# A change to a kernel

A Trainium2 kernel in raw Bass. Each change is traced through the code before it is run; then its result is given, and at the end why.

## The inputs

From the reference program:

~~~python
kernel_name = 'mk_recurrent_d2_jaxref_r8_7746d0'
~~~

The reference program's inputs, by name, type and shape:

~~~text
L0_attn_x: float32 [16, 256, 128]
L0_attn_Wq: float32 [128, 128]
L0_attn_bq: float32 [128]
L0_attn_Wk: float32 [128, 128]
L0_attn_bk: float32 [128]
L0_attn_Wv: float32 [128, 128]
L0_attn_bv: float32 [128]
L0_attn_Wo: float32 [128, 128]
L0_attn_bo: float32 [128]
L0_attn_rel_bias: float32 [16, 257]
L0_ffn_W1: float32 [8, 128, 512]
L0_ffn_b1: float32 [8, 512]
L0_ffn_W2: float32 [8, 512, 128]
L0_ffn_b2: float32 [8, 128]
L0_ffn_gate_W: float32 [128, 8]
L0_ffn_shared_W: float32 [128, 128]
L0_ffn_shared_b: float32 [128]
L0_ffn_gamma: float32 [128]
L0_ffn_beta: float32 [128]
L1_attn_norm_weight: float32 [128]
L1_attn_w_qkv: float32 [384, 128]
L1_attn_temperature: float32 [8, 1, 1]
L1_attn_w_out: float32 [128, 128]
L1_ffn_rW1: float32 [128, 256]
L1_ffn_rb1: float32 [256]
L1_ffn_rW2: float32 [256, 4]
L1_ffn_rb2: float32 [4]
L1_ffn_We1: float32 [4, 128, 512]
L1_ffn_be1: float32 [4, 512]
L1_ffn_We2: float32 [4, 512, 128]
L1_ffn_be2: float32 [4, 128]
~~~

## The kernel

This version passes the check below. Parts that the changes do not touch are left out, as marked.

~~~python
import concourse.bass as bass
from concourse import mybir
from contextlib import ExitStack
NB, S, D = 16, 256, 128
P = 128
T = NB * S // P
H0, DK = 16, 8
MAXREL = 128
NREL = 2 * MAXREL + 1
E0, E1, HID = 8, 4, 512
HC = HID // P
# ... lines 12 to 17 stand in the diff
TOK = NB * S
EROWS = 4
NOWHERE = 1e6
def tiles_for(experts):
    n = (TOK * TOPK - experts) // TS + experts
    return -(-n // NWB) * NWB
NJ0, NJ1 = tiles_for(E0), tiles_for(E1)
# ... lines 25 to 28 left out
TERMS = sum(n for _, _, n in RUNS)
STK = (TERMS + 1) * DK
STORES = 2 * len(RUNS)
HALF = P // 2
BW = S + P
# ... lines 34 to 37 left out
QSCALE = float(DK) ** -0.5
OFF = -1e30
class Steps:
    def __init__(self, eng, sem):
        self.eng, self.sem, self.base, self.k, self.it, self.per = eng, sem, 0, 0, None, 0
    def did(self, ins):
        self.k += 1
        return ins.then_inc(self.sem, 1)
    def sync(self):
        at = self.base + self.k
        self.eng.wait_ge(self.sem, at if self.it is None else self.it * self.per + at)
# ... lines 49 to 56 left out
def staged(eng, stages):
    head = 2 * -(-max(lag for _, lag in stages) // 2)
# ... lines 59 to 64 left out
    with eng.Fori(0, (NB - head) // 2) as it:
        for v in range(2):
            for stage, lag in stages:
                at = head + v - lag
                stage(it * 2 + at, at % 2, it + at // 2)
    for i in range(NB, NB + max(lag for _, lag in stages)):
        peeled(i)
def some(ap, at, n):
    return ap[:, at:at + n] if isinstance(at, int) else ap[:, bass.ds(at, n)]
def one(ap, at):
    return ap[:, at, :] if isinstance(at, int) else ap[:, bass.ds(at, 1), :].rearrange("p o d -> p (o d)")
def over(ap, n):
    return bass.AP(tensor=ap.tensor, offset=ap.offset, ap=list(ap.ap) + [[0, n]])
def mid(ap, n):
    a = list(ap.ap)
    return bass.AP(tensor=ap.tensor, offset=ap.offset, ap=[a[0], [0, n]] + a[1:])
def build(nc, x, wpack, vectors, shb, relb, wcat0, wcat1, out):
    fp32, bf16, i32, u32 = mybir.dt.float32, mybir.dt.bfloat16, mybir.dt.int32, mybir.dt.uint32
    ALU, ACT, AX = mybir.AluOpType, mybir.ActivationFunctionType, mybir.AxisListType
    ext_dram = nc.dram_tensor("ext_dram", [2, H0, EXT], fp32, kind="Internal").ap()
# ... lines 85 to 87 left out
    ctx = ExitStack()
    with ctx:
        def sb(name, shape, dt=fp32):
            return ctx.enter_context(nc.sbuf_tensor(name, shape, dt))
        def sem(name):
            return ctx.enter_context(nc.semaphore(name))
# ... lines 94 to 102 left out
        biasT = sb("biasT", [P, H0, BW])
        biasA = sb("biasA", [P, H0, BW], bf16)
        packed = sb("packed", [P, WPACK])
        at = 0
        parts = []
        for n in PACK:
            parts.append(packed[:, at:at + n])
            at += n
# ... lines 111 to 117 left out
        ext_sb = sb("ext_sb", [H0, EXT])
        extr_sb = sb("extr_sb", [H0, EXT])
# ... lines 120 to 122 left out
        identb = sb("identb", [P, P], bf16)
# ... lines 124 to 153 left out
        work = sb("work", [P, 13312])
        def carve():
            at = [0]
            def take(n, dt=fp32):
                words = n if dt == fp32 else n // 2
                a = work[:, at[0]:at[0] + words]
                at[0] += words
                assert at[0] <= 13312, at
                return a if dt == fp32 else a.bitcast(dt)
# ... lines 163 to 180 stand in the diff
        wb = [take(WROW) for _ in range(NWB)]
        xg = [take(2 * XW).rearrange("p (s w) -> p s w", s=2) for _ in range(2)]
        hb = [take(HC * TS).rearrange("p (c s) -> p c s", c=HC) for _ in range(2)]
        yb = [take(2 * D).rearrange("p (s d) -> p s d", s=2) for _ in range(2)]
        yid = [take(2).bitcast(i32) for _ in range(NWB)]
        yw = [take(2) for _ in range(NWB)]
        take = carve()
        cc = [take(D) for _ in range(2)]
        uu = take(NB * D).rearrange("p (b o) -> p b o", b=NB)
        pr = [take(2 * D) for _ in range(2)]
        x2 = [take(2 * D).rearrange("p (j d) -> p j d", j=2) for _ in range(2)]
        x2T = [take(2 * P) for _ in range(2)]
        nsq = take(2 * NB).rearrange("p (b k) -> p b k", b=NB)
        rin = take(2 * NB).rearrange("p (b k) -> p b k", b=NB)
        nt1, nt2 = take(2 * NB), take(2 * NB)
        gk = [take(D) for _ in range(2)]
        gm = [take(D) for _ in range(2)]
        at1 = [take(D) for _ in range(2)]
        an = [take(D) for _ in range(2)]
        ms = [take(D) for _ in range(2)]
        ps_ = [take(D) for _ in range(2)]
# ... lines 202 to 215 stand in the diff
        block = ctx.enter_context(nc.Block())
        def phase_sems(phase, l, names):
            return {n: sem(f"{phase}{l}_{n}") for n in names}
        PRE = ["xs", "xs_saved", "T", "xT", "gs", "lg"]
        pre = [phase_sems("pre", 0, PRE + ["sh", "shg", "qkv", "qkf", "v", "split", "pieces", "stored0", "stored1"]),
               phase_sems("pre", 1, PRE + ["rh1", "rhs"])]
        ROU = ["lgx", "exped", "A", "cum", "routed", "scattered"]
# ... lines 223 to 228 left out
        s_out, s_x2 = sem("out_stored"), sem("x_back")
        A0 = phase_sems("attend", 0, ["init", "stk00", "stk01", "stk10", "stk11", "v_sb", "A", "Ared", "mT", "nmT", "M0", "M1", "B", "S", "E", "PV", "oTs",
                                      "To", "on", "Tn", "onT", "wo", "s", "s2"])
        A1 = phase_sems("attend", 1, ["x2", "C", "Cs", "U", "pr", "nn", "nns",
                            "x2b", "T", "x2T", "G", "gk", "GT", "gm", "mx", "exp", "rs", "an", "M", "Ms", "Pm", "Ps", "F", "s"])
# ... lines 234 to 236 left out
        def _(sp):
# ... lines 238 to 241 left out
            for dst, src in ((packed[:, :], wpack), (vec[:, :], vectors.partition_broadcast(P)),
                             (shb_sb[:, :], shb.unsqueeze(0))):
                sp.dma_start(dst, src).then_inc(s_w, 16)
# ... lines 245 to 248 left out
            sp.dma_start(strip, bass.AP(tensor=ext_dram.tensor, offset=0, ap=[[1, P], [EXT, H0], [1, BW]])
# ... lines 250 to 258 left out
            with sp.Fori(0, NB // 2) as it:
                for u in range(2):
                    b = it * 2 + u
                    sp.wait_ge(pre[0]["pieces"], b + 1)
                    for i in range(2):
                        r = 0
                        for qp, kp, n in RUNS:
                            dst = stk_dram[i, bass.ds(b * D, D), r:r + n, :]
                            src = pieces[u][:, kp:kp + n, S:2 * S] if i else bass.AP(
                                tensor=pieces[u].tensor, offset=pieces[u].offset + qp * 2 * S,
                                ap=[list(pieces[u].ap)[0], [0, n], [1, S]])
                            sp.dma_start(dst, src).then_inc(pre[0][f"stored{u}"], 16)
                            r += n
            sp.dma_start(biasT[:, :, :], bass.AP(tensor=ext_dram.tensor, offset=H0 * EXT, ap=[[1, P], [EXT, H0], [1, BW]])
# ... lines 273 to 279 stand in the diff
                    rows = slice(e * HALF, e * HALF + STK)
                    ts = slice(g * 4, g * 4 + 4)
                    def src(i):
# ... lines 283 to 289 stand in the diff
                    sp.dma_start(qst[u][e * HALF + STK - 1:e * HALF + STK, g * 4:g * 4 + 4, :],
                                 nmaxT[g][e:H0 // 2:2, :]).then_inc(A0[f"M{g}"], 16)
            for b in range(2):
                for g in range(2):
                    load_stacks(b, b, g)
            store_empty(0)
            place_maxima(0, 0, 0)
            with sp.Fori(0, NB // 2 - 1) as it:
# ... lines 298 to 307 stand in the diff
            place_maxima(NB - 1, 1, 1)
            store_empty(1)
            for l, nj in enumerate((NJ0, NJ1)):
                m = moe[l]
                xgv = xg_dram[l].rearrange("(j s p) w -> j p s w", s=2, p=P)
                wcat = (wcat0, wcat1)[l]
                def load(j, v):
# ... lines 315 to 317 left out
                    src = xgv[j] if isinstance(j, int) else xgv[bass.ds(j, 1)].rearrange("o p s w -> p (o s) w")
                    sp.dma_start(xg[u], src).then_inc(m[f"xg{u}"], 16)
                    sp.wait_ge(m["y"], j + 1)
                    at = widx[0:1, j:j + 1] if isinstance(j, int) else widx[0:1, bass.ds(j, 1)]
                    row = sp.value_load(at, min_val=0, max_val=((E0, E1)[l] - 1) * P)
                    sp.dma_start(wb[v], wcat[bass.ds(row, P), :]).then_inc(m[f"W{v}"], 16)
# ... lines 324 to 330 stand in the diff
                sp.wait_ge(m["stored0"], 16 * nj)
                sp.wait_ge(m["stored1"], 16 * nj)
                yv = yg_dram[l][0:TOPK * TOK, :].rearrange("(k t p) d -> p k t d", k=TOPK, p=P)
                for q in range(4):
                    for k in range(TOPK):
                        sp.dma_start(yy[:, k, q * 8:q * 8 + 8, :], yv[:, k, q * 8:q * 8 + 8, :]).then_inc(com[l][f"g{q}"], 16)
# ... lines 337 to 342 left out
        def _(pool):
# ... lines 344 to 376 left out
            g.tensor_copy(identb[:, :], ident[:, :]).then_inc(s_c, 1)
            def save(l):
                m = pre[l]
                with pool.Fori(0, NB // 2) as it:
                    for u in range(2):
                        b = it * 2 + u
                        pool.wait_ge(m["xs"], b + 1)
                        g.tensor_copy(xn_sb[l][:, bass.ds(b * 2, 2), 0:D], xs[u][:, :, :]).then_inc(m["xs_saved"], 1)
            def route_and_scatter(l):
# ... lines 386 to 388 left out
                for k in range(TOPK):
                    st.did(g.tensor_scalar(xn_sb[l][:, :, D], tokf[:, :], float(k * TOK), None, ALU.add))
                    st.link(g.tensor_copy(xn_sb[l][:, :, D + 1], wk[k][:, :]))
                    for t in range(T):
                        g.indirect_dma_start(
                            out=xg_dram[l], out_offset=bass.IndirectOffsetOnAxis(ap=sloti[k][:, t:t + 1].bitcast(u32), axis=0),
                            in_=xn_sb[l][:, t, :], in_offset=None).then_inc(rou[l]["scattered"], 16)
                    pool.wait_ge(rou[l]["scattered"], 16 * T * (k + 1))
            def store_outputs(l, nj):
                m = moe[l]
                with pool.Fori(0, nj // NWB) as it:
                    for v in range(NWB):
                        j, u = it * NWB + v, v % 2
                        outputs = pool.to_reg(j + 5)
                        pool.wait_ge(m["ids"], 3 + v)
                        pool.wait_ge(m["y"], outputs)
                        for s_ in range(2):
                            g.indirect_dma_start(
                                out=yg_dram[l], out_offset=bass.IndirectOffsetOnAxis(ap=yid[v][:, s_:s_ + 1].bitcast(u32), axis=0),
                                in_=yb[u][:, s_, :], in_offset=None).then_inc(m[f"stored{u}"], 16)
# ... lines 409 to 416 stand in the diff
            route_and_scatter(1)
            store_outputs(1, NJ1)
        @block.tensor
        def _(pe):
            mm, tr = nc.tensor.matmul, nc.tensor.transpose
            pe.wait_ge(s_c, 10)
            pe.wait_ge(s_w, 16 * NW)
            def pre_pe(l):
                m = pre[l]
                def transposes(b, u, turn):
                    pe.wait_ge(m["xs"], b + 1)
                    pe.wait_ge(m["xT"], b + 1)
                    tr(bank[u][:, 0:P], xs[u][:, 0, :], ident[:, :])
                    tr(bank[u][:, P:2 * P], xs[u][:, 1, :], ident[:, :]).then_inc(m["T"], 1)
                def project(b, u, turn):
                    pe.wait_ge(m["xT"], b + 3)
                    pe.wait_ge(m["qkf"], b + 1)
                    for i in range(2):
                        last = mm(bank[6 + u][:, i * S:(i + 1) * S], wqk_sb[:, i * D:(i + 1) * D], xT[u][:, :],
                                  start=True, stop=True)
                    last.then_inc(m["qkv"], 1)
# ... lines 438 to 440 left out
                    for j in range(2):
                        mm(bank[2 + u][:, S + j * D:S + (j + 1) * D], xT[u][:, j * P:(j + 1) * P], wv_sb[:, :],
                           start=True, stop=True)
                        mm(bank[2 + u][:, j * E0:(j + 1) * E0], xT[u][:, j * P:(j + 1) * P], gate_sb[:, :],
                           start=True, stop=True)
                        o = bank[4 + u][:, j * D:(j + 1) * D]
                        mm(o, xT[u][:, j * P:(j + 1) * P], shw_sb[:, :], start=True, stop=False)
                        last = mm(o, ones[0:1, :], shb_sb[:, :], start=False, stop=True)
                    last.then_inc(m["gs"], 1)
                def router_hidden(b, u, turn):
                    pe.wait_ge(m["xT"], b + 3)
                    pe.wait_ge(m["rhs"], b + 1)
                    for c in range(2):
                        last = mm(bank[4 + u][:, c * S:(c + 1) * S], rw1_sb[:, c * P:(c + 1) * P], xT[u][:, :],
                                  start=True, stop=True)
                    last.then_inc(m["rh1"], 1)
                def router_logits(b, u, turn):
                    pe.wait_ge(m["rhs"], b + 3)
                    pe.wait_ge(m["lg"], b + 1)
                    for j in range(2):
                        for c in range(2):
                            last = mm(bank[2 + u][:, j * E1:(j + 1) * E1], rh[u][:, c, j * P:(j + 1) * P],
                                      rw2_sb[:, c, :], start=(c == 0), stop=(c == 1))
                    last.then_inc(m["gs"], 1)
# ... lines 465 to 467 left out
                    staged(pe, [(transposes, 1), (router_hidden, 2), (router_logits, 3)])
            def route_pe(l, ne):
                pe.wait_ge(rou[l]["A"], 1)
                pe.wait_ge(pre[l]["lg"], 2 + NB)
                mm(bank[0][:, 0:T * ne], below[:, :], rt[3][:, 0:T * ne], start=True, stop=True)
                mm(bank[1][:, 0:T * ne], ones[:, :], rt[3][:, 0:T * ne], start=True, stop=True).then_inc(rou[l]["cum"], 1)
# ... lines 474 to 518 stand in the diff
            def transpose_back(b):
                pe.wait_ge(a["on"], b * 2 + 2)
                for q in range(2):
                    last = tr(PX[:, q * P:(q + 1) * P], on[:, q, :], ident[:, :])
                last.then_inc(a["Tn"], 1)
            def project_out(b):
                pe.wait_ge(a["onT"], b + 1)
# ... lines 526 to 566 stand in the diff
            project_out(NB - 1)
            def experts(l, nj):
                m = moe[l]
                XT, HP, YP = bank[0:2], (bank[2:4], bank[4:6]), bank[6:8]
                def transposes(j, u, half):
                    pe.wait_ge(m[f"xg{u}"], half * 16 + 16)
                    pe.wait_ge(m["xT"], j + 1)
                    tr(XT[u][:, 0:P], xg[u][:, 0, 0:D], ident[:, :])
                    tr(XT[u][:, P:2 * P], xg[u][:, 1, 0:D], ident[:, :]).then_inc(m["T"], 1)
                def up(j, v, fourth):
# ... lines 577 to 580 left out
                    for c in range(HC):
                        last = mm(HP[u][c // 2][:, (c % 2) * TS:(c % 2 + 1) * TS], wb[v][:, c * P:(c + 1) * P], xT[u][:, :],
                                  start=True, stop=True)
                        if c % 2:
                            last.then_inc(m["up"], 1)
                def down(j, v):
# ... lines 587 to 589 left out
                    for s_ in range(2):
                        for c in range(HC):
                            last = mm(YP[u][:, s_ * D:(s_ + 1) * D], hb[u][:, c, s_ * P:(s_ + 1) * P],
                                      wb[v][:, HID + c * D:HID + (c + 1) * D], start=(c == 0), stop=(c == HC - 1))
                    last.then_inc(m["down"], 1)
# ... lines 595 to 616 left out
            a = A1
            pe.wait_ge(s_wf, 1)
            def gram(b, u, turn):
                pe.wait_ge(a["x2"], b + 1)
                pe.wait_ge(a["Cs"], b + 1)
                for j in range(2):
                    last = mm(bank[u][:, 0:D], x2[u][:, j, :], x2[u][:, j, :], start=(j == 0), stop=(j == 1))
                last.then_inc(a["C"], 1)
            def gram_times_weights(b, u, turn):
                pe.wait_ge(a["Cs"], b + 3)
                pe.wait_ge(a["pr"], b + 1)
                mm(bank[2 + u][:, 0:2 * D], cc[u], wqk1_sb[:, :], start=True, stop=True).then_inc(a["U"], 1)
            def norms(b, u, turn):
                pe.wait_ge(a["pr"], b + 3)
                pe.wait_ge(a["nns"], b + 1)
                for k in range(2):
                    last = mm(bank[4 + u][:, k:k + 1], pr[u][:, k * D:(k + 1) * D], ones[:, 0:1], start=True, stop=True)
                last.then_inc(a["nn"], 1)
            staged(pe, [(gram, 1), (gram_times_weights, 2), (norms, 3)])
            pe.wait_ge(a["nns"], NB + 2)
            def similarity(b, u, turn):
                pe.wait_ge(a["gk"], b + 1)
                mm(bank[2 + u][:, 0:D], wqk1_sb[:, D:2 * D], one(uu, b), start=True, stop=True).then_inc(a["G"], 1)
            def transpose_similarity(b, u, turn):
                pe.wait_ge(a["gk"], b + 3)
                pe.wait_ge(a["gm"], b + 1)
                tr(bank[4 + u][:, 0:P], gk[u], ident[:, :]).then_inc(a["GT"], 1)
            def weights_times_out(b, u, turn):
                pe.wait_ge(a["an"], b + 3)
                pe.wait_ge(a["Ms"], b + 1)
                mm(bank[6][:, 0:D], an[u], wo1_sb[:, :], start=True, stop=True).then_inc(a["M"], 1)
            def times_values(b, u, turn):
                pe.wait_ge(a["Ms"], b + 2)
                pe.wait_ge(a["Ps"], b + 1)
                mm(bank[1][:, 0:D], wv1_sb[:, :], ms[u], start=True, stop=True).then_inc(a["Pm"], 1)
            def transpose_rows(b, u, turn):
                pe.wait_ge(a["x2b"], b + 1)
                pe.wait_ge(a["x2T"], b + 2)
                tr(bank[0][:, 0:P], x2[u][:, 0, :], ident[:, :])
                tr(bank[0][:, P:2 * P], x2[u][:, 1, :], ident[:, :]).then_inc(a["T"], 1)
            def rows_times_all(b, u, turn):
# ... lines 658 to 660 left out
                for j in range(2):
                    last = mm(bank[7][:, j * D:(j + 1) * D], x2T[u][:, j * P:(j + 1) * P], ps_[u], start=True, stop=True)
                last.then_inc(a["F"], 1)
            staged(pe, [(similarity, 0), (transpose_similarity, 1), (weights_times_out, 3), (transpose_rows, 4),
                        (times_values, 4), (rows_times_all, 5)])
            experts(1, NJ1)
        @block.scalar
        def _(act):
            A = nc.scalar.activation
            act.sem_inc(pre[0]["xT"], 2)
# ... lines 671 to 678 stand in the diff
                act.sem_inc(A1[n], c)
            act.wait_ge(s_w, 16 * NW)
            A(et_c, temp_c, ACT.Exp).then_inc(s_act, 1)
            act.wait_ge(s_wf, 1)
            def pre_act(l):
                m = pre[l]
                def transposed(b, u, turn):
                    act.wait_ge(m["T"], b + 1)
                    act.wait_ge(m["gs"], b + 1)
                    A(xT[u][:, :], bank[u][:, 0:2 * P], ACT.Copy).then_inc(m["xT"], 1)
                def projected(b, u, turn):
                    act.wait_ge(m["qkv"], b + 1)
                    act.wait_ge(m["split"], b * 3 + 2)
                    A(qkf[u][:, 0:S], bank[6 + u][:, 0:S], ACT.Identity, scale=QSCALE, bias=bqs_c)
                    A(qkf[u][:, S:2 * S], bank[6 + u][:, S:2 * S], ACT.Identity, bias=bk_c).then_inc(m["qkf"], 1)
                    act.wait_ge(m["gs"], b + 3)
                    A(some(sh_sb, b * 2, 2), bank[4 + u][:, 0:2 * D].rearrange("p (j d) -> p j d", j=2), ACT.Copy
                      ).then_inc(m["sh"], 1)
                def hidden(b, u, turn):
                    act.wait_ge(m["rh1"], b + 3)
                    act.wait_ge(m["gs"], b + 1)
                    A(rh[u][:, 0, :], bank[4 + u][:, 0:S], ACT.Gelu, bias=rb1_sb[:, 0:1])
                    A(rh[u][:, 1, :], bank[4 + u][:, S:2 * S], ACT.Gelu, bias=rb1_sb[:, 1:2]).then_inc(m["rhs"], 1)
                if l == 0:
                    staged(act, [(transposed, 1), (projected, 2)])
                    act.wait_ge(s_strip, 16)
                    A(biasA[:, :, :], bass.AP(tensor=strip.tensor, offset=strip.offset + BW - 1,
                                              ap=[list(strip.ap)[0], [BW, H0], [-1, BW]]), ACT.Copy).then_inc(s_ba, 1)
                    act.wait_ge(m["sh"], NB + 2)
                    A(sh_sb, sh_sb, ACT.Gelu).then_inc(m["shg"], 1)
                else:
                    staged(act, [(hidden, 2)])
            def route_act(l, ne):
                act.wait_ge(rou[l]["lgx"], 1)
                A(rt[0][:, 0:T * ne], rt[0][:, 0:T * ne], ACT.Exp).then_inc(rou[l]["exped"], 1)
# ... lines 714 to 753 stand in the diff
            act.wait_ge(pre[0]["v"], NB + 2)
            fetch_values(0, 0)
            copy_maxima(0, 0)
            attend_act(0, 0, first=True)
            with act.Fori(0, NB // 2 - 1) as it:
                attend_act(it * 2 + 1, 1)
                attend_act(it * 2 + 2, 0)
            attend_act(NB - 1, 1, ahead=False)
            copy_group(NB - 1, 3)
            add_value_bias(NB - 1)
            def experts(l, nj):
                m = moe[l]
                with act.Fori(0, nj // NWB) as it:
                    for v in range(NWB):
# ... lines 768 to 770 left out
                        for c in range(HC):
# ... lines 772 to 774 left out
                            A(hb[u][:, c, :], bank[2 + 2 * u + c // 2][:, (c % 2) * TS:(c % 2 + 1) * TS], ACT.Gelu,
                              bias=wb[v][:, bc:bc + 1]).then_inc(m["gelu"], 1)
            def silus(l):
                for q in range(4):
                    act.wait_ge(com[l]["z"], q + 1)
                    A(yy[:, 0, q * 8:q * 8 + 8, :], yy[:, 0, q * 8:q * 8 + 8, :], ACT.Silu).then_inc(com[l]["silu"], 1)
            experts(0, NJ0)
            act.wait_ge(com[0]["stats"], 1)
            for t in range(8, T):
                ins = A(yy[:, 0, t, :], yy[:, 0, t, :], ACT.Identity, scale=rstd[:, t:t + 1], bias=var[:, t:t + 1])
# ... lines 785 to 789 left out
            a = A1
            def copy_gram(b, u, turn):
                act.wait_ge(a["C"], b + 3)
                act.wait_ge(a["U"], b + 1)
                A(cc[u], bank[u][:, 0:D], ACT.Copy).then_inc(a["Cs"], 1)
            staged(act, [(copy_gram, 1)])
            def exponents(b, u, turn):
                act.wait_ge(a["mx"], b + 1)
                act.wait_ge(a["an"], b + 1)
                A(at1[u], gm[u], ACT.Exp, bias=nm1[u], accum_out=sm1[u]).then_inc(a["exp"], 1)
            def copy_product(b, u, turn):
                act.wait_ge(a["M"], b + 3)
                act.wait_ge(a["Pm"], b + 1)
                A(ms[u], bank[6][:, 0:D], ACT.Copy).then_inc(a["Ms"], 1)
            def copy_rows(b, u, turn):
                act.wait_ge(a["T"], b + 3)
                act.wait_ge(a["F"], b + 1)
                A(x2T[u], bank[0][:, 0:2 * P], ACT.Copy).then_inc(a["x2T"], 1)
            def scale_product(b, u, turn):
                act.wait_ge(a["Pm"], b + 3)
                A(ps_[u], bank[1][:, 0:D], ACT.Copy, scale=nw_c).then_inc(a["Ps"], 1)
# ... lines 811 to 814 left out
        def _(dve):
            V = nc.vector
            st = Steps(dve, s_dve)
            for m in pre:
                dve.sem_inc(m["lg"], 2)
                dve.sem_inc(m["gs"], 2)
            dve.sem_inc(pre[0]["v"], 2)
            dve.sem_inc(pre[0]["split"], 6)
            for u in range(2):
# ... lines 824 to 831 stand in the diff
            for n, c in (("pr", 2), ("nns", 2), ("gk", 2), ("gm", 2), ("s", 1), ("U", 2), ("F", 2), ("C", 2), ("nn", 2),
                         ("GT", 2), ("exp", 2), ("M", 2), ("an", 2), ("Pm", 2), ("T", 2)):
                dve.sem_inc(A1[n], c)
            def rsqrt(y, v, t1, t2, shape_i=None):
                yi, vi = y.bitcast(i32), v.bitcast(i32)
                st.link(V.tensor_scalar(t1.bitcast(i32), vi, 1, None, ALU.logical_shift_right))
                st.link(V.tensor_scalar(yi, t1.bitcast(i32), -1.0, float(0x5f3759df), ALU.mult, ALU.add))
                for _ in range(3):
# ... lines 840 to 843 left out
            def take_stats(src, q):
                for t in range(q * 8, q * 8 + 8):
                    st.did(V.bn_stats(stats[:, t, :], src(t)))
# ... lines 847 to 859 left out
            def pre_dve(l, ne):
                m = pre[l]
                src = (x_sb, xres)[l]
                def normalise(b, u, turn):
                    if not isinstance(b, int) or b >= 2:
                        dve.wait_ge(m["T"], b - 1)
                        dve.wait_ge(m["xs_saved"], b - 1)
                    for j in range(2):
                        t = b * 2 + j
                        last = V.tensor_scalar(xs[u][:, j, :], one(src, t), some(mean, t, 1), some(rstd, t, 1),
                                               ALU.subtract, ALU.mult)
                    last.then_inc(m["xs"], 1)
                def transposed(b, u, turn):
# ... lines 873 to 875 left out
                def split(b, u, turn):
                    dve.wait_ge(m["qkf"], b + 3)
                    dve.wait_ge(m[f"stored{u}"], turn * (STORES * 16) + STORES * 16)
                    hi, mi, lo = (pieces[u][:, c, :] for c in range(3))
                    V.tensor_copy(hi, qkf[u]).then_inc(m["split"], 1)
                    dve.wait_ge(m["split"], b * 3 + 7)
                    V.tensor_tensor(qkr, qkf[u], hi, ALU.subtract).then_inc(m["split"], 1)
                    dve.wait_ge(m["split"], b * 3 + 8)
                    V.tensor_copy(mi, qkr).then_inc(m["split"], 1)
                    dve.wait_ge(m["split"], b * 3 + 9)
                    V.tensor_tensor(lo, qkr, mi, ALU.subtract).then_inc(m["pieces"], 1)
                def logits(b, u, turn):
# ... lines 888 to 900 left out
            def route(l, ne, nj, wcat_rows=P):
# ... lines 902 to 915 left out
                for k in range(TOPK):
                    src = logit if k == 0 else e1
# ... lines 918 to 923 left out
                    st.link(V.tensor_tensor(e2, src, over(tmpa[:, :], ne), ALU.is_equal))
# ... lines 925 to 929 left out
                V.tensor_tensor(rt[3][:, 0:n], hot[0][:, 0:n], hot[1][:, 0:n], ALU.add).then_inc(r["A"], 1)
# ... lines 931 to 944 left out
                first = et_(rt[1])[:, :, 0]
                cnt, tend, tmp, off = (e[:, 0:ne] for e in ecnt)
                st.link(V.tensor_tensor(cnt, et_(rt[0])[:, :, T - 1], first, ALU.subtract))
# ... lines 948 to 952 left out
                st.link(V.scalar_tensor_tensor(off, tmp, float(TS), first, ALU.mult, ALU.subtract))
# ... lines 954 to 966 left out
            V.tensor_copy(ext_sb[:, 0:lo], ext_sb[:, lo:lo + 1].broadcast_to([H0, lo])).then_inc(s_edge, 1)
            V.tensor_copy(ext_sb[:, hi:EXT], ext_sb[:, hi - 1:hi].broadcast_to([H0, EXT - hi])).then_inc(s_edge, 1)
            dve.wait_ge(s_edge, 2)
            es = ext_sb[:, :]
            V.tensor_copy(extr_sb[:, :], bass.AP(tensor=es.tensor, offset=es.offset + EXT - 1, ap=[list(es.ap)[0], [-1, EXT]])
# ... lines 972 to 978 left out
            V.tensor_scalar(wqk1_sb[:, :], wqk1_sb[:, :], nw_c, None, ALU.mult).then_inc(s_wf, 1)
            pre_dve(0, E0)
            dve.wait_ge(s_c, 10)
            dve.wait_ge(pre[0]["sh"], NB + 2)
            for i in (4, 5):
                V.memset(bank[i][:, :], 0.0).then_inc(A0["init"], 1)
# ... lines 985 to 1004 stand in the diff
                o = bank[6 + q][:, :].rearrange("p (h c) -> p h c", c=32)
                V.reciprocal(rden[:, q, :], o[:, :, DK]).then_inc(a["s2"], 1)
                dve.wait_ge(a["s2"], b * 2 + (q + 1))
                V.tensor_tensor(on[:, q, :].rearrange("p (h d) -> p h d", d=DK), o[:, :, 0:DK],
                                over(rden[:, q, :], DK), ALU.mult).then_inc(a["on"], 1)
            def keep_result(b):
                dve.wait_ge(a["wo"], b + 1)
                dst = s_sb[:, 2 * b:2 * b + 2, :] if isinstance(b, int) else s_sb[:, bass.ds(b * 2, 2), :]
# ... lines 1013 to 1028 stand in the diff
                attend_dve(it * 2 + 2)
            attend_dve(NB - 1, ahead=False)
            for q in range(2):
                normalise_outputs(NB - 1, q)
            keep_result(NB - 1)
            def experts(l, nj):
                m = moe[l]
                def copy_rows(j, v, half):
# ... lines 1037 to 1040 left out
                    if not isinstance(j, int) or j >= NWB:
                        dve.wait_ge(m[f"stored{u}"], half * 32 - 32)
                    V.tensor_tensor(yid[v], xg[u][:, :, D], spare[:, j * 2:j * 2 + 2] if isinstance(j, int) else
                                    spare[:, bass.ds(j * 2, 2)], ALU.min)
                    V.tensor_copy(yw[v], xg[u][:, :, D + 1]).then_inc(m["ids"], 1)
                def outputs(j, v, half):
                    u = v % 2
                    dve.wait_ge(m["down"], j + 3)
                    if not isinstance(j, int) or j >= 2:
# ... lines 1050 to 1093 left out
            for q in range(4):
                z, r_, s_ = (b_[:, q * 8:q * 8 + 8, :] for b_ in (yy[:, 0], xres, s_sb))
# ... lines 1096 to 1106 left out
            a = A1
# ... lines 1108 to 1110 left out
            def scale_rows(b, u, name, used):
                dve.wait_ge(a[used], b + 1)
                for j in range(2):
                    t = b * 2 + j
                    last = V.tensor_scalar(x2[u][:, j, :], one(xn1, t)[:, 0:D] if isinstance(t, int) else
                                           xn1[:, bass.ds(t, 1), 0:D].rearrange("p o d -> p (o d)"),
                                           some(rrms, t, 1), None, ALU.mult)
                last.then_inc(a[name], 1)
            def products(b, u, turn):
# ... lines 1120 to 1123 left out
            def keep_norms(b, u, turn):
                dve.wait_ge(a["nn"], b + 3)
                V.tensor_copy(one(nsq, b), bank[4 + u][:, 0:2]).then_inc(a["nns"], 1)
            staged(dve, [(lambda b, u, turn: scale_rows(b, u, "x2", "C"), 0), (products, 2), (keep_norms, 3)])
# ... lines 1128 to 1132 left out
            def inverse_norm(b, k):
                return rin[:, b, k:k + 1] if isinstance(b, int) else rin[:, bass.ds(b, 1), k]
            def scale_by_keys(b, u, turn):
# ... lines 1136 to 1138 left out
            def scale_by_queries(b, u, turn):
# ... lines 1140 to 1145 left out
            def normalise_weights(b, u, turn):
# ... lines 1147 to 1149 left out
                dve.wait_ge(a["M"], b + 1)
                V.tensor_scalar(an[u], at1[u], rs1[u], None, ALU.mult).then_inc(a["an"], 1)
            def keep_result1(b, u, turn):
# ... lines 1153 to 1155 left out
            staged(dve, [(scale_by_keys, 0), (scale_by_queries, 1), (normalise_weights, 2),
                         (lambda b, u, turn: scale_rows(b, u, "x2b", "T"), 3), (keep_result1, 5)])
# ... lines 1158 to 1160 left out
            for q in range(4):
                z, r_, s_ = (b_[:, q * 8:q * 8 + 8, :] for b_ in (yy[:, 0], xres, s_sb))
# ... lines 1163 to 1203 left out
~~~

## The check

Each version is built for the chip and then run in the instruction-level simulator with its race detector on. The run must end, and the outputs must be finite and agree with the reference within bounds. A version can fail by a data race, a semaphore race, a deadlock, NaN or inf, wrong values, a read of memory that it has not written, or a refusal by the build. The simulator fills memory that was never written with NaN and refuses most reads of bytes that still belong to an earlier tile. The race detector takes semaphore waits and drains, with what follows from them, as order. Queue order serves between TensorE's matmuls and transposes, except in the row-tile case below; on another engine it does not order a compute instruction's write after an earlier compute instruction's read, whatever the distance. It also counts as data races, when nothing orders them, two engines on one PSUM bank and 32-partition quadrant, reads included; two matmuls from different row tiles of one tiling mode into one bank and quadrant; and two Pool instructions in which different Q7 cores both read or both write the same 16 partitions, the cores being counted from each operand's start partition. A wait on an engine's compute instruction covers its earlier compute instructions. Most reads of SBUF or PSUM bytes last written under another tensor's name are refused, padding included.

## Change 1, to the kernel above

~~~diff
--- before.py
+++ after.py
@@ -12,6 +12,7 @@
 H1, DH1 = 8, 16
 TS = 256
 TOPK = 2
+NPAIR = H0 // 2
 NSC = 4
 NWB = 4
 XW = D + 2
@@ -163,18 +164,17 @@
             return take
         take = carve()
         qst = [take(H0 // 2 * S, bf16).rearrange("p (t s) -> p t s", s=S) for _ in range(2)]
-        kst = [take(H0 * S, bf16).rearrange("p (t e s) -> p t e s", e=2, s=S) for _ in range(2)]
+        kst = [take(H0 // 2 * S, bf16).rearrange("p (t s) -> p t s", s=S) for _ in range(2)]
         strip = work[:, 0:H0 * BW].rearrange("p (h u) -> p h u", h=H0)
         vaug = [take(2 * H0 * (DK + 1)).rearrange("p (k h c) -> p k h c", k=2, h=H0) for _ in range(2)]
         nmax = take(2 * H0, bf16).rearrange("p (q h) -> p q h", q=2)
         nmaxT = [take(S, bf16) for _ in range(2)]
-        scores = [take(2 * S) for _ in range(NSC)]
-        probs = [take(2 * S) for _ in range(NSC)]
+        scores = [take(4 * S) for _ in range(NSC)]
         oT = take(4 * S).rearrange("p (g s) -> p g s", g=4)
         on = take(2 * D).rearrange("p (q d) -> p q d", q=2)
         onT = take(2 * P)
         rden = take(2 * H0).rearrange("p (q h) -> p q h", q=2)
-        qkf, qkr = scores[0:2], scores[2]
+        qkf, qkr = [s[:, 0:2 * S] for s in scores[0:2]], scores[2][:, 0:2 * S]
         pieces = [yyf[:, TOK + u * 3 * S:TOK + (u + 1) * 3 * S].bitcast(bf16).rearrange("p (c s) -> p c s", c=3)
                   for u in range(2)]
         take = carve()
@@ -202,14 +202,15 @@
         nm1 = [take(1) for _ in range(2)]
         sm1 = [take(1) for _ in range(2)]
         rs1 = [take(1) for _ in range(2)]
-        bank = [ctx.enter_context(nc.psum_tensor(f"bank{i}", [P, 512], fp32)) for i in range(8)]
+        wide = [ctx.enter_context(nc.psum_tensor(f"wide{i}", [P, 1024], fp32)) for i in range(4)]
+        bank = [wide[i // 2][:, i % 2 * 512:(i % 2 + 1) * 512] for i in range(8)]
         bq_c, bk_c, bv_c, nw_c, temp_c = (cols[:, i:i + 1] for i in range(5))
         bqs_c, et_c = (more[:, i:i + 1] for i in range(2))
         s_x = [sem(f"x{q}_loaded") for q in range(4)]
         s_w, s_wf = sem("weights_loaded"), sem("weights_folded")
         s_c, s_cc = sem("constants_made"), sem("constant_steps")
         s_relb, s_edge, s_extd, s_strip = sem("relb_loaded"), sem("edges_filled"), sem("ext_stored"), sem("strip_loaded")
-        s_bt, s_ba, s_stk0 = sem("biasT_loaded"), sem("biasA_made"), sem("stacks_zeroed")
+        s_bt, s_ba = sem("biasT_loaded"), sem("biasA_made")
         s_zero, s_fill = sem("zero_made"), sem("last_rows_stored")
         s_xgz = [sem(f"xg{l}_emptied") for l in range(2)]
         s_dve, s_pool, s_act = sem("dve_steps"), sem("pool_steps"), sem("act_steps")
@@ -273,7 +274,7 @@
                          ).then_inc(s_bt, 16)
             for u in range(2):
                 sp.wait_ge(pre[0][f"stored{u}"], (NB // 2 + 1) * STORES * 16)
-            sp.wait_ge(s_stk0, 1)
+            sp.wait_ge(s_ba, 1)
             sp.wait_ge(s_fill, 32)
             def load_stacks(b, u, g):
                 for e in range(2):
@@ -283,7 +284,7 @@
                         heads = stk_dram[i, b * D:b * D + D] if isinstance(b, int) else stk_dram[i, bass.ds(b * D, D)]
                         return heads.rearrange("(t e d) r s -> (d r) t e s", e=2, d=DK)[:, ts, e, :]
                     sp.dma_start(qst[u][rows, ts, :], src(0)).then_inc(A0[f"stk{u}{g}"], 16)
-                    sp.dma_start(kst[u][rows, ts, e, :], src(1)).then_inc(A0[f"stk{u}{g}"], 16)
+                    sp.dma_start(kst[u][rows, ts, :], src(1)).then_inc(A0[f"stk{u}{g}"], 16)
             def place_maxima(n, u, g):
                 sp.wait_ge(A0["nmT"], n * 2 + (g + 1))
                 for e in range(2):
@@ -298,10 +299,10 @@
                 for u in range(2):
                     b = it * 2 + u
                     place_maxima(b, u, 1)
-                    sp.wait_ge(A0["B"], b * 16 + (32 + 8))
+                    sp.wait_ge(A0["B"], b * NPAIR + NPAIR // 2)
                     load_stacks(b + 2, u, 0)
                     place_maxima(b + 1, 1 - u, 0)
-                    sp.wait_ge(A0["B"], b * 16 + (32 + 16))
+                    sp.wait_ge(A0["B"], b * NPAIR + NPAIR)
                     load_stacks(b + 2, u, 1)
             place_maxima(NB - 2, 0, 1)
             place_maxima(NB - 1, 1, 0)
@@ -324,7 +325,7 @@
                 sp.wait_ge(rou[l]["scattered"], 16 * TOPK * T)
                 if l == 0:
                     sp.dma_start(xres, xv).then_inc(s_x2, 16)
-                sp.wait_ge((A0, A1)[l]["s"], NB + (2, 1)[l])
+                sp.wait_ge((A0, A1)[l]["s"], NB + l)
                 with sp.Fori(0, nj // NWB) as it:
                     for v in range(NWB):
                         load(it * NWB + v, v)
@@ -409,8 +410,6 @@
             for u in range(2):
                 g.memset(vaug[u], 1.0).then_inc(A0["init"], 1)
             save(0)
-            pool.wait_ge(s_ba, 1)
-            g.memset(work[:, 0:H0 * BW], 0.0).then_inc(s_stk0, 1)
             route_and_scatter(0)
             store_outputs(0, NJ0)
             save(1)
@@ -474,45 +473,60 @@
             pre_pe(0)
             route_pe(0, E0)
             a = A0
-            PA, PB, PO, PX, PY = bank[0:2], bank[2:4], bank[4:6], bank[6], bank[7]
-            PXh = PX[:, :].bitcast(bf16)
-            def max_scores(n, u, pair, i):
-                t, qt = i // 2, i % 2
-                o = PA[i % 2]
-                if i % 8 == 0:
-                    pe.wait_ge(a[f"stk{u}{i // 8}"], pair * 64 + 64)
-                pe.wait_ge(a["Ared"], n * 16 + (i + 1))
-                mm(o[:, :], qst[u][:, t, qt * P:(qt + 1) * P], kst[u][:, t, :, :], start=True, stop=False)
-                v = P * (1 - qt)
-                mm(o[:, :], identb[:, :], biasA[:, 2 * t:2 * t + 2, v:v + S], start=False, stop=True).then_inc(a["A"], 1)
+            PA, PB, PO, PM, PX, PY = wide[0], wide[1], bank[4], bank[5], bank[6], bank[7]
+            PMh = PM.bitcast(bf16)
+            def pair_rows(e):
+                return slice(e * HALF, e * HALF + STK)
+            def max_scores(n, u, turn, t):
+                if t % 4 == 0:
+                    pe.wait_ge(a[f"stk{u}{t // 4}"], turn * 64 + 64)
+                if not isinstance(n, int) or n or t:
+                    pe.wait_ge(a["Ared"], n * NPAIR + t)
+                for e in range(2):
+                    b_ = biasA[:, 2 * t + e, :]
+                    mm(PA[:, e * 2 * S:(e + 1) * 2 * S], identb[:, :],
+                       bass.AP(tensor=b_.tensor, offset=b_.offset, ap=[list(b_.ap)[0], [P, 2], [1, S]]),
+                       start=True, stop=False)
+                for c in range(2):
+                    qt = 1 - c
+                    for e in range(2):
+                        last = mm(PA[:, (2 * e + c) * S:(2 * e + c + 1) * S], qst[u][pair_rows(e), t, qt * P:(qt + 1) * P],
+                                  kst[u][pair_rows(e), t, :], start=False, stop=c == 1)
+                last.then_inc(a["A"], 1)
             def transpose_maxima(n, g):
-                pe.wait_ge(a["Ared"], n * 16 + (8 * g + 10))
+                pe.wait_ge(a["Ared"], n * NPAIR + (4 * g + 4))
+                if not isinstance(n, int) or n or g:
+                    pe.wait_ge(a["nmT"], n * 2 + g)
                 for q in range(2):
-                    last = tr(PXh[0:H0 // 2, q * P:(q + 1) * P], nmax[:, q, 8 * g:8 * g + 8], identb[:, :])
+                    last = tr(PMh[0:H0 // 2, q * P:(q + 1) * P], nmax[:, 1 - q, 8 * g:8 * g + 8], identb[:, :])
                 last.then_inc(a["mT"], 1)
-            def exp_scores(b, u, h):
-                o = PB[h % 2]
-                if h % 8 == 0:
-                    pe.wait_ge(a[f"M{h // 8}"], b * 32 + 32)
-                pe.wait_ge(a["S"], b * 16 + (h + 1))
+            def exp_scores(b, u, t):
+                if t % 4 == 0:
+                    pe.wait_ge(a[f"M{t // 4}"], b * 32 + 32)
+                if not isinstance(b, int) or b or t:
+                    pe.wait_ge(a["S"], b * NPAIR + t)
                 for k in range(2):
-                    last = mm(o[:, k * S:(k + 1) * S], kst[u][:, h // 2, h % 2, k * P:(k + 1) * P], qst[u][:, h // 2, :],
-                              start=True, stop=True)
+                    for e in range(2):
+                        last = mm(PB[:, (2 * e + k) * S:(2 * e + k + 1) * S], kst[u][pair_rows(e), t, k * P:(k + 1) * P],
+                                  qst[u][pair_rows(e), t, :], start=True, stop=True)
                 last.then_inc(a["B"], 1)
-            def weigh_values(b, u, h):
-                gr, i = h // 4, h % 4
-                pe.wait_ge(a["E"], b * 16 + (h + 1 + NSC))
-                if h == 0:
+            def weigh_values(b, u, gr):
+                pe.wait_ge(a["E"], b * NPAIR + (2 * gr + 2))
+                if gr == 0:
                     pe.wait_ge(a["v_sb"], b + 1)
-                if i == 0:
-                    pe.wait_ge(a["oTs"], b * 4 + (gr + 1))
+                if not isinstance(b, int) or b or gr:
+                    pe.wait_ge(a["oTs"], b * 4 + gr)
                 for k in range(2):
-                    last = mm(PO[gr % 2][32 * i:32 * i + DK + 1, 0:S], vaug[u][:, k, h, :], probs[h % NSC][:, k * S:(k + 1) * S],
-                              start=(k == 0), stop=(k == 1))
+                    for i in range(4):
+                        sc = scores[(2 * gr + i // 2) % NSC]
+                        at = (2 * (i % 2) + k) * S
+                        last = mm(PO[32 * i:32 * i + DK + 1, 0:S], vaug[u][:, k, 4 * gr + i, :], sc[:, at:at + S],
+                                  start=(k == 0), stop=(k == 1))
                 last.then_inc(a["PV"], 1)
             def transpose_outputs(b, q):
-                pe.wait_ge(a["oTs"], b * 4 + 6)
-                pe.wait_ge(a["s"], b + 1)
+                pe.wait_ge(a["oTs"], b * 4 + 4)
+                if not isinstance(b, int) or b:
+                    pe.wait_ge(a["s"], b - 1)
                 for gr in range(4):
                     last = tr(bank[6 + q][:, gr * P:(gr + 1) * P], oT[:, gr, q * P:(q + 1) * P], ident[:, :])
                 last.then_inc(a["To"], 1)
@@ -526,41 +540,37 @@
                 for q in range(2):
                     last = mm(PY[:, q * D:(q + 1) * D], onT[:, q * P:(q + 1) * P], wo_sb[:, :], start=True, stop=True)
                 last.then_inc(a["wo"], 1)
-            def attend(b, u, pair, first=False, ahead=True):
-                for h in range(H0):
-                    exp_scores(b, u, h)
+            def attend(b, u, turn, first=False, ahead=True):
+                for t in range(NPAIR):
+                    exp_scores(b, u, t)
                     if ahead:
-                        max_scores(b + 1, 1 - u, pair, h)
-                    if h > 1:
-                        weigh_values(b, u, h - 2)
-                    elif not first:
-                        weigh_values(b - 1, 1 - u, H0 - 2 + h)
-                    if h == 1:
+                        max_scores(b + 1, 1 - u, turn, t)
+                    if t == 0 and not first:
+                        weigh_values(b - 1, 1 - u, 3)
+                    elif t in (2, 4, 6):
+                        weigh_values(b, u, t // 2 - 1)
+                    if t == 0:
                         transpose_maxima(b, 1)
-                    elif h in (5, 6) and not first:
-                        pe.wait_ge(a["nmT"], b * 2 + 2)
-                        transpose_outputs(b - 1, h - 5)
-                    elif h == 8 and not first:
+                    elif t in (2, 3) and not first:
+                        transpose_outputs(b - 1, t - 2)
+                    elif t == 5 and not first:
                         transpose_back(b - 1)
-                    elif h == 12 and not first:
+                    elif t == 7 and not first:
                         project_out(b - 1)
-                    elif h == 10 and ahead:
-                        if not first:
-                            pe.wait_ge(a["onT"], b)
+                    if t == 5 and ahead:
                         transpose_maxima(b + 1, 0)
             pe.wait_ge(s_ba, 1)
             pe.wait_ge(a["init"], 4)
             pe.wait_ge(rou[0]["routed"], 1)
-            for i in range(H0):
-                max_scores(0, 0, 0, i)
+            for t in range(NPAIR):
+                max_scores(0, 0, 0, t)
             transpose_maxima(0, 0)
             attend(0, 0, 0, first=True)
             with pe.Fori(0, NB // 2 - 1) as it:
                 attend(it * 2 + 1, 1, it + 1)
                 attend(it * 2 + 2, 0, it + 1)
             attend(NB - 1, 1, 0, ahead=False)
-            for h in (H0 - 2, H0 - 1):
-                weigh_values(NB - 1, 1, h)
+            weigh_values(NB - 1, 1, 3)
             for q in range(2):
                 transpose_outputs(NB - 1, q)
             transpose_back(NB - 1)
@@ -671,8 +681,6 @@
             act.sem_inc(pre[0]["sh"], 2)
             act.sem_inc(pre[0]["qkf"], 2)
             act.sem_inc(pre[1]["rhs"], 2)
-            for n, c in (("E", NSC), ("oTs", 2)):
-                act.sem_inc(A0[n], c)
             for m in moe:
                 act.sem_inc(m["gelu"], 8)
             for n, c in (("Cs", 2), ("x2T", 2), ("Ms", 1), ("Ps", 1)):
@@ -714,40 +722,40 @@
             pre_act(0)
             route_act(0, E0)
             a = A0
-            PO, PX = bank[4:6], bank[6]
+            PO, PM, PX = bank[4], bank[5], bank[6]
             def fetch_values(n, u):
-                act.wait_ge(a["PV"], n * 16 + 16)
+                if not isinstance(n, int) or n >= 2:
+                    act.wait_ge(a["PV"], n * 4 - 4)
                 src = vall[:, 2 * n:2 * n + 2, :] if isinstance(n, int) else vall[:, bass.ds(n * 2, 2), :]
                 A(vaug[u][:, :, :, 0:DK], src.rearrange("p k (h d) -> p k h d", d=DK), ACT.Copy).then_inc(a["v_sb"], 1)
             def copy_maxima(n, g):
-                act.wait_ge(a["mT"], n * 2 + (g + 3))
+                act.wait_ge(a["mT"], n * 2 + (g + 1))
                 if not isinstance(n, int) or n:
                     act.wait_ge(a[f"M{g}"], n * 32)
-                A(nmaxT[g][0:H0 // 2, :], PX[:, :].bitcast(bf16)[0:H0 // 2, 0:S], ACT.Copy).then_inc(a["nmT"], 1)
+                A(nmaxT[g][0:H0 // 2, :], PM.bitcast(bf16)[0:H0 // 2, 0:S], ACT.Copy).then_inc(a["nmT"], 1)
             def copy_group(b, gr, first=False):
-                act.wait_ge(a["PV"], b * 16 + (4 * gr + 36))
+                act.wait_ge(a["PV"], b * 4 + (gr + 1))
                 if not first:
                     act.wait_ge(a["To"], b * 2)
-                A(oT[:, gr, :], PO[gr % 2][:, 0:S], ACT.Copy).then_inc(a["oTs"], 1)
+                A(oT[:, gr, :], PO[:, 0:S], ACT.Copy).then_inc(a["oTs"], 1)
             def add_value_bias(b):
                 act.wait_ge(a["Tn"], b + 1)
                 A(onT, PX[:, 0:2 * P], ACT.Identity, bias=bv_c).then_inc(a["onT"], 1)
             def attend_act(b, u, first=False, ahead=True):
-                for h in range(H0):
-                    act.wait_ge(a["S"], b * 16 + (h + 3))
-                    act.wait_ge(a["PV"], b * 16 + (h + 33 - NSC))
-                    A(probs[h % NSC], scores[h % NSC], ACT.Exp).then_inc(a["E"], 1)
-                    if h == 2:
+                for t in range(NPAIR):
+                    act.wait_ge(a["S"], b * NPAIR + (t + 1))
+                    A(scores[t % NSC], scores[t % NSC], ACT.Exp).then_inc(a["E"], 1)
+                    if t == 0 and not first:
+                        copy_group(b - 1, 3)
+                    elif t == 1:
                         copy_maxima(b, 1)
-                    elif h == 3 and not first:
-                        copy_group(b - 1, 3)
-                    elif h == 4 and ahead:
+                    elif t == 2 and ahead:
                         fetch_values(b + 1, 1 - u)
-                    elif h % 4 == 3 and h > 3:
-                        copy_group(b, h // 4 - 1, first)
-                    elif h == 9 and not first:
+                    elif t in (3, 5, 7):
+                        copy_group(b, t // 2 - 1, first)
+                    elif t == 6 and not first:
                         add_value_bias(b - 1)
-                    elif h == 12 and ahead:
+                    if t == 6 and ahead:
                         copy_maxima(b + 1, 0)
             act.wait_ge(s_c, 10)
             act.wait_ge(a["init"], 4)
@@ -824,8 +832,6 @@
                 dve.sem_inc(pre[0][f"stored{u}"], STORES * 16)
             dve.sem_inc(pre[1]["rh1"], 2)
             dve.sem_inc(pre[1]["xT"], 2)
-            for n, c in (("s", 2), ("Ared", 2), ("S", 2), ("B", 32), ("PV", 32), ("mT", 2)):
-                dve.sem_inc(A0[n], c)
             for m in moe:
                 for n, c in (("xT", 2), ("y", 4), ("ids", 2), ("T", 2), ("up", 4), ("down", 2)):
                     dve.sem_inc(m[n], c)
@@ -985,20 +991,22 @@
             route(0, E0, NJ0)
             a = A0
             dve.wait_ge(s_bt, 16)
-            def reduce_maxima(n, i):
-                t, qt = i // 2, i % 2
-                dve.wait_ge(a["A"], n * 16 + (i + 1))
-                if i % 8 == 0:
-                    dve.wait_ge(a["mT"], n * 2 + (i // 8 + 1))
-                V.tensor_reduce(nmax[:, qt, 2 * t:2 * t + 2], bank[i % 2][:, :].rearrange("p (h k) -> p h k", h=2),
+            def reduce_maxima(n, t):
+                dve.wait_ge(a["A"], n * NPAIR + (t + 1))
+                if t % 4 == 0 and (not isinstance(n, int) or n):
+                    dve.wait_ge(a["mT"], n * 2 + (t // 4 - 1))
+                V.tensor_reduce(nmax[:, :, 2 * t:2 * t + 2].rearrange("p c e -> p e c"),
+                                wide[0][:, :].rearrange("p (e c k) -> p e c k", e=2, c=2),
                                 AX.X, ALU.max, negate=True).then_inc(a["Ared"], 1)
-            def add_bias(b, h):
-                dve.wait_ge(a["B"], b * 16 + (h + 33))
-                dve.wait_ge(a["E"], b * 16 + (h + 1))
-                bt = biasT[:, h, :]
-                V.tensor_tensor(scores[h % NSC].rearrange("p (j q) -> p j q", j=2),
-                                bank[2 + h % 2][:, :].rearrange("p (j q) -> p j q", j=2),
-                                bass.AP(tensor=bt.tensor, offset=bt.offset + S - 1, ap=[list(bt.ap)[0], [P, 2], [-1, S]]),
+            def add_bias(b, t):
+                dve.wait_ge(a["B"], b * NPAIR + (t + 1))
+                if not isinstance(b, int) or b or t >= NSC:
+                    dve.wait_ge(a["PV"], b * 4 + (t // 2 - 1))
+                bt = biasT[:, 2 * t, :]
+                V.tensor_tensor(scores[t % NSC].rearrange("p (e j q) -> p e j q", e=2, j=2),
+                                wide[1][:, :].rearrange("p (e j q) -> p e j q", e=2, j=2),
+                                bass.AP(tensor=bt.tensor, offset=bt.offset + S - 1,
+                                        ap=[list(bt.ap)[0], [BW, 2], [P, 2], [-1, S]]),
                                 ALU.add).then_inc(a["S"], 1)
             def normalise_outputs(b, q):
                 dve.wait_ge(a["To"], b * 2 + (q + 1))
@@ -1013,16 +1021,16 @@
                 V.tensor_tensor(dst, bank[7][:, 0:2 * D].rearrange("p (q d) -> p q d", q=2), mid(bo_bc[:, :], 2),
                                 ALU.add).then_inc(a["s"], 1)
             def attend_dve(b, first=False, ahead=True):
-                for h in range(H0):
-                    add_bias(b, h)
+                for t in range(NPAIR):
+                    add_bias(b, t)
                     if ahead:
-                        reduce_maxima(b + 1, h)
-                    if h in (6, 7) and not first:
-                        normalise_outputs(b - 1, h - 6)
-                    elif h == 13 and not first:
+                        reduce_maxima(b + 1, t)
+                    if t in (3, 4) and not first:
+                        normalise_outputs(b - 1, t - 3)
+                    elif t == 7 and not first:
                         keep_result(b - 1)
-            for i in range(H0):
-                reduce_maxima(0, i)
+            for t in range(NPAIR):
+                reduce_maxima(0, t)
             attend_dve(0, first=True)
             with dve.Fori(0, NB // 2 - 1) as it:
                 attend_dve(it * 2 + 1)
~~~

### Trace

1. Hunks in order.
- `NPAIR = 8`.
- `kst` is halved, `scores` doubled, `probs` dropped, and `qkf`/`qkr` become slices of `scores`. All of these are carved from `work`.
- PSUM becomes four `wide` tensors, with `bank[i]` as a view of one.
- `s_stk0` goes. SP waits `s_ba` instead, and the Pool memset of `work[:, 0:H0*BW]` goes.
- `load_stacks` drops the `e` index of `kst`. SP's `B` waits change, and the `s` wait becomes `NB + l`.
- PE: `max_scores`, `exp_scores` and `weigh_values` work by pair or group, and maxima move to `PM`, bank 5.
- The initial credits on `E, oTs, s, Ared, S, B, PV, mT` go.
- ACT: exponentials in place, new waits.
- DVE: reduce and add per pair, with the `t` schedule halved.

2. Semaphore counts without credits.
- `Ared`: at n=1, t=0 PE waits 8, the eight reductions of n=0. PA is single-buffered, so that is exact.
- `S`: at b=1, t=0 the wait is 8, which is right.
- `mT` in `reduce_maxima`: n=1, t=0 waits 1; n=1, t=4 waits 2. `transpose_maxima(0,0)` and `(0,1)` produce those.
- `PV` in `add_bias`: b=0, t=4 waits 1, so group 0 has read scores[0] and scores[1]. b=1, t=0 waits 3, so group 2 has read slots 0 and 1. Both are exact.
- `fetch_values`: n=2 waits 4, the end of b=0.
- `B` for SP: b=0 waits 4, then 8, matching `t` groups 0 to 3 and 4 to 7.
- `transpose_outputs` inside the loop has b = it*2, so the first trip waits `s >= -1`. The Trainium skill does not say how a negative wait value behaves; this stays a small unknown.

3. Do two row tiles share a bank? In `max_scores`, e=0 uses partitions from 0 and writes columns 0 to 511 of wide[0], bank 0. e=1 starts at partition 64 and writes 512 to 1023, bank 1. `exp_scores` splits the same way over banks 2 and 3. No conflict. The bias matmul has K=128, starts a whole bank of 512 columns, and both halves then accumulate. c=0 is qt=1 at bias offset 0, and c=1 is qt=0 at offset P. `nmax[:, 1 - q]` undoes that swap.

4. `weigh_values` opens four groups in bank 4 at partitions 32i before closing them. The Trainium skill's PSUM page makes a start clear bits only per bank and written quadrant. Nine rows at 32i stay in quadrant i, so the four groups do not disturb each other. Rows 9 to 31 hold the `init` memset of bank 4.

5. Are rows STK to 63 of the stacks, no longer zeroed, read? `pair_rows(e)` stops at `e*HALF + STK`, and `load_stacks` writes exactly those rows, so the dropped memset leaves no unwritten read there.

6. Space in `work`, in 4-byte words:
- `qst`: `take(2048, bf16)` is 1024 words, two of them: 0 to 2048.
- `kst` now: 1024 words, two of them: 2048 to 4096. Formerly each was 2048 words, ending at 6144.
- `vaug`: 288 each: 4096 to 4672.
- `nmax`: 32 bf16, 16 words: to 4688.
- `nmaxT`: 128 each: to 4944.
- `scores`: 1024 each: 4944, 5968, 6992 and 8016, ending at 9040.
- `oT` 1024, `on` 256, `onT` 256, `rden` 32 bring the end to 10608, under 13312.

7. `strip = work[:, 0:H0 * BW]` is unchanged. BW = S + P = 384, so H0*BW = 6144 words. It used to end exactly where `kst` ended. What lies in 4096 to 6144 now? Both `vaug`, `nmax`, `nmaxT`, all of scores[0], and words 5968 to 6144 of scores[1].

8. Who touches those words while the strip is live?
- SP issues `sp.dma_start(strip, ...)`, which counts `s_strip`. It comes before SP's wait for `pre[0]["pieces"]`, so it belongs to the preparation phase.
- ACT reads the strip into `biasA` only after `staged(act, [(transposed, 1), (projected, 2)])`, behind `act.wait_ge(s_strip, 16)`.
- During that same `staged`, `projected` writes `qkf[u]`, now words 4944 to 5456 for u=0 and 5968 to 6480 for u=1. DVE's `split` reads them.
- Pool runs `g.memset(vaug[u], 1.0)` on words 4096 to 4672, before `save(0)`.

9. Does any wait order these? ACT's `projected` waits `qkv`, `split` and `gs`, none of which counts the strip DMA. The only printed wait on `s_strip` in ACT follows all the `qkf` writes. In the other direction SP would have to wait for the last `split` before the DMA. Its printed wait on `pieces` comes after the strip issue, and the few lines just before that issue are left out. They come ahead of SP's own stores of the pieces. `split(b)` for b >= 2 waits `stored{u}`, which those later SP stores must count, so SP could not wait for all `qkf` use before the strip without a cycle. So later `qkf` writes must overlap the strip's lifetime, and words 4944 to 5456 are written by both the DMA and ACT.

10. Consequences beyond the overlap: `biasA` for the upper heads takes `qkf` data, and if the DMA lands after the Pool memset the ones column of `vaug` is lost, giving wrong denominators. These are values met later than the unordered accesses.

11. Bank 7 on the last trip. `keep_result(14)` is issued at t=7 of `attend_dve(15)`, after `add_bias(15, 7)`. PE's last `weigh_values` waits E 128, which reaches only `add_bias(15, 7)`. `transpose_outputs(15, 1)` then writes `bank[7]` behind `oTs` 64 and `s >= 14`, while `keep_result(14)` makes `s` 15. Nothing orders the DVE read of bank 7 before that TensorE write. On middle trips `exp_scores` waits a later `add_bias`, which covers it, so only the tail is open. This is a second race of the same kind.

12. Weighing: shrinking `kst` moved live buffers under `strip`, and the strip DMA against the ACT `qkf` writes (and the Pool memset) is unordered in the printed lines, early in the run. The bank 7 race would come much later. Wrong values and the negative wait rank behind. The forecast is a data race reported first.

Verdict before the run: it fails with a data race (chance of passing: 4 in 100).

### Result

The version failed with a data race.

~~~text
RaceCondition: Single-core race (core 0)
WRITE(work) without proper synchronization with prior op WRITE(work) which is Pool instruction #29, but this WRITE is only synchronized with Pool instructions through #4. The current op is SDMA packets on HWDGE queue of SP (qSPDynamicHW) engines 0,1,2,3,4,5,6,7,8,9,10,11,12,13,14,15 (#10 on engine 0).
Prior Instruction I-669 :  PL Memset out=[dt.float32@work_set+4096:[[13312, 128], [1, 288]]] mode=Const constant=1065353216  update:S[attend0_init]++1
Current Instruction I-64 :  SP DMACopy wait:S[ext_stored]>=32 out=[dt.float32@work_set:[[13312, 128], [384, 16], [1, 384]]] in=[dt.float32@ext_dram_set:[[1, 128], [511, 16], [1, 384]]] queue=qSPDynamicHW mode=Copy oob_is_err=True cce_op=AluOpType.bypass single_packet=False ant_dge_precooked=True  update:S[strip_loaded]+=16
~~~

## Trying a fix

Steps 7 to 9 found it: SP's I-64 writes 6144 words of `work`; Pool's I-669 set `vaug[0]`, 288 words at 4096, unordered. Padding after `kst` must move all such buffers beyond `strip`. Step 11's bank 7 race needs `s >= b`, which also removes the negative wait.

~~~diff
--- before.py
+++ after.py
@@ -167,4 +167,5 @@
         kst = [take(H0 // 2 * S, bf16).rearrange("p (t s) -> p t s", s=S) for _ in range(2)]
         strip = work[:, 0:H0 * BW].rearrange("p (h u) -> p h u", h=H0)
+        take(H0 * (BW - S))
         vaug = [take(2 * H0 * (DK + 1)).rearrange("p (k h c) -> p k h c", k=2, h=H0) for _ in range(2)]
         nmax = take(2 * H0, bf16).rearrange("p (q h) -> p q h", q=2)
@@ -527,5 +528,5 @@
                 pe.wait_ge(a["oTs"], b * 4 + 4)
                 if not isinstance(b, int) or b:
-                    pe.wait_ge(a["s"], b - 1)
+                    pe.wait_ge(a["s"], b)
                 for gr in range(4):
                     last = tr(bank[6 + q][:, gr * P:(gr + 1) * P], oT[:, gr, q * P:(q + 1) * P], ident[:, :])
~~~

The pad takes 2048 words, so `vaug` starts at 6144 and the carve ends at 12656, below 13312. Only the stacks share `strip`, and their loads wait for `s_ba`. `keep_result(b - 1)` depends on `project_out(b - 1)`, already issued before `transpose_outputs(b, q)`, so the stronger wait adds no cycle. What remains is a fault in the new pair matmuls, such as their stop flags, that the early race hid. Chance of passing: 82 in 100.

The patched version passed the check.

The run confirms the layout repair; it was not run on a chip. Both hunks ran together, so the `s` wait is not proven alone. The pad gives up 2048 words of `work`, exactly what shrinking `kst` freed. "Only the stacks share `strip`" holds for the attention carve only: `wb`, from a later carve, starts at word 0 too, but loads after SP's `s` wait. The run shows no fault in the pair matmuls.

## Why change 1 failed

The deciding rule is the check's: a DMA's write and an engine's write to the same bytes need an order that follows from waits or drains, and SP's strip load waits on nothing that covers Pool's memset. Before the change the layout protected these lines, since `vaug` began exactly where `strip` ended. A chip would be harmed: if the load lands after the memset, the ones column `DK` is lost, since `fetch_values` fills only `0:DK`. The Trainium skill's page "Trainium Architecture — The Big Picture" calls unsynced concurrent access to the same memory a real hazard.

The trace in hindsight. Steps 6 and 7 decided it, and their sums recount correctly. Steps 8 and 12 name the reported memset, but only beside the ACT `qkf` writes, which the trace put first; that pair overlaps in the code, but no run reported it.

Step 9 leaned partly on left-out lines before the strip issue. For the memset, the detector's finding that the load follows Pool only through #4 settles that doubt.

Step 11's tail race holds on recount: `s >= 14` is met before `keep_result(14)` makes it 15. No run reported it, as the first race stopped the run. The patched version waits for 15 there, and its first loop trip waits for 0, so the negative wait of step 2 is gone; how a negative value behaves was never tested.

To carry over. When a buffer carved from a shared region shrinks, recompute where every later buffer starts and compare it with each fixed-range view of the region, such as `strip`; then look for a wait between the view's load and each user of the newly covered words.
